# A change to a kernel

A Trainium2 kernel in raw Bass. Each change is traced through the code before it is run; then its result is given, and at the end why.

## The inputs

The reference program's inputs, by name, type and shape:

~~~text
x: float32 [8, 256, 128]
ctx_1024: float32 [8, 512, 128]
L0_attn_Wq: float32 [128, 128]
L0_attn_bq: float32 [128]
L0_attn_Wk: float32 [128, 128]
L0_attn_bk: float32 [128]
L0_attn_Wv: float32 [128, 128]
L0_attn_bv: float32 [128]
L0_attn_Wo: float32 [128, 128]
L0_attn_bo: float32 [128]
L0_xattn_Wq: float32 [128, 128]
L0_xattn_bq: float32 [128]
L0_xattn_Wk: float32 [128, 128]
L0_xattn_bk: float32 [128]
L0_xattn_Wv: float32 [128, 128]
L0_xattn_bv: float32 [128]
L0_xattn_Wo: float32 [128, 128]
L0_xattn_bo: float32 [128]
L0_ffn_router_w: float32 [8, 128]
L0_ffn_gate_w: float32 [8, 352, 128]
L0_ffn_up_w: float32 [8, 352, 128]
L0_ffn_down_w: float32 [8, 128, 352]
~~~

## The kernel

This version passes the check below. Parts that the changes do not touch are left out, as marked.

~~~python
from contextlib import ExitStack
import concourse.bass as bass
from concourse import mybir
F32 = mybir.dt.float32
F32R = mybir.dt.float32r
BF16 = mybir.dt.bfloat16
I32 = mybir.dt.int32
U32 = mybir.dt.uint32
ALU = mybir.AluOpType
ACT = mybir.ActivationFunctionType
AX = mybir.AxisListType
P = 128
# ... lines 13 to 18 stand in the diff
END = ("y2", "x2T", "lg", "ct")
PROJ = ("q2", "k2", "v2", "nq", "nk")
SELF = ("qk1", "v1", "s1", "p1T", "y1", "x1T")
TURN = ("T0", "T1", "aT")
SLOTS = {0: (("q2", "X"), ("k2", "Y")), 3: (("v2", "Y"), ("qk1", "X"), ("T0", "X")), 4: (("T1", "Y"), ("aT", "X"), ("worst", "Y")),
         5: (("s1", "Y"), ("v1", "X")), 6: (("y2", "X"),), 7: (("p1T", "Y"),), 8: (("nq", "X"),), 9: (("y1", "Y"),),
         10: (("x2T", "X"),), 11: (("nk", "Y"),), 12: (("lg", "X"),), 13: (("x1T", "Y"),), 14: (("ct", "X"),)}
ORDER = tuple(s for n in range(CH) for s in SLOTS.get(n, ()))
BANK = dict(ORDER)
SLOT = {step: n for n, steps in SLOTS.items() for step, _ in steps}
ASIDE = {"aT": 5, "x2": 8, "x1": 11, "outputs": 15}
LOOP = (2, 6)
def parts(i, B):
# ... lines 32 to 36 left out
        for step, bank in ORDER:
# ... lines 38 to 41 left out
def wait_apart(eng, w, sem, count):
    if isinstance(count, int):
        eng.wait_ge(sem, count)
        return
    eng.compute_val(count)
    eng.wait_ge(w["sem"], w["n"])
    eng.wait_ge(sem, count)
# ... lines 49 to 55 left out
    QT, NE = r["rank"].shape[1:]
    link(V.tensor_reduce(r["top"][:], logits, AX.X, ALU.max))
    for n in range(QT):
        last = V.scalar_tensor_tensor(r["rank"][:, n], logits[:, n], r["top"][:, n:n + 1], route["rank"], ALU.is_equal, ALU.mult)
    link(last)
    link(V.tensor_reduce(r["first"][:], r["rank"][:], AX.X, ALU.max))
    return V.tensor_tensor(r["chosen"][:], r["rank"][:], r["first"][:].unsqueeze(2).broadcast_to([P, QT, NE]), ALU.is_equal)
def count_chosen(mm, bank, r, w):
    NE = r["rank"].shape[2]
    first, second = r["chosen"][:, 0], r["chosen"][:, 1]
    earlier, ones = w["counting"][:, 0], w["counting"][:, 1]
# ... lines 67 to 72 left out
    QT, NE = r["rank"].shape[1:]
# ... lines 74 to 90 left out
def list_tiles(V, link, w):
    r, c = w["list"], w["route_consts"]
    NS, NE = r["past"].shape[1:]
    NT = r["over"].shape[2]
# ... lines 95 to 104 left out
    link(V.tensor_tensor(r["before"][:], r["tiles"][:], r["ends"][:], ALU.subtract))
# ... lines 106 to 111 left out
def fill_up(eng, w, experts_, tiles, filled_up):
    NE, NT = w["list"]["over"].shape[1:]
    for e in experts_:
        start = e * (NT + 1) * P
        row = eng.value_load(w["list"]["next_slot"][0:1, e:e + 1], min_val=start, max_val=start + (NT + 1 - tiles) * P)
        eng.dma_start(w["slots"][bass.ds(row, tiles * P)].rearrange("(n p) c -> p n c", p=P),
                      w["empty"][:].unsqueeze(1).broadcast_to([P, tiles, w["empty"].shape[1]])).then_inc(filled_up, 16)
ROUTE_LINKS = 7
def attention(nc, ctx, w, io):
    B, S, D = io["x"].shape
    SC = io["ctxT"].shape[1] // B
    QT, KT = S // P, SC // P
# ... lines 124 to 126 left out
    def number(step, i, back=0):
        if isinstance(i, int):
            return at[step, i - back]
        first = at[step, lo - back]
        each = at[step, lo + 1] - at[step, lo]
        return first + each * (i - lo)
# ... lines 133 to 138 left out
    def sb(name, shape, dt=F32):
        return ctx.enter_context(nc.sbuf_tensor(name, shape, dt))
    def sem(name):
        return ctx.enter_context(nc.semaphore(name))
# ... lines 143 to 156 left out
    st1 = sb("st1", [P, QT, 6])
    mv1 = sb("mv1", [P, QT, 2])
    ve1 = sb("ve1", [P, QT])
# ... lines 160 to 172 stand in the diff
    oS = sb("oS", [P, G, S])
    oT = sb("oT", [P, 2, S])
    rden = sb("rden", [P, S])
    rden_rows = sb("rden_rows", [P, QT, H])
    att_rows = sb("att_rows", [P, QT, E, H])
# ... lines 178 to 183 left out
    x2s = sb("x2s", [P, QT, D + 4])
    x2T = sb("x2T", [P, S])
    half = sb("half", [P, QT])
# ... lines 187 to 194 stand in the diff
    psO = ctx.enter_context(nc.psum_tensor("psO", [P, G, S], F32))
    psX = ctx.enter_context(nc.psum_tensor("psX", [P, 512], F32))
    psY = ctx.enter_context(nc.psum_tensor("psY", [P, 512], F32))
    ps = {"X": psX, "Y": psY}
    filled = {"X": sem("X_filled"), "Y": sem("Y_filled")}
    taken = {"X": sem("X_taken"), "Y": sem("Y_taken")}
    xT_in, xrow_in, ctx_in = sem("xT_in"), sem("xrow_in"), sem("ctx_in")
    xb_ready, rstd1_ready, x1b_ready, rstd2_ready = (
        sem(n) for n in ("xb_ready", "rstd1_ready", "x1b_ready", "rstd2_ready"))
    tokens_ready, routed, chosen_ready, slots_ready = (
        sem(n) for n in ("tokens_ready", "routed", "chosen_ready", "slots_ready"))
    next_ready, listed, filled_up = sem("next_slots_ready"), sem("listed"), sem("filled_up")
    half_set, rden_rows_ready = sem("half_set"), sem("rden_rows_ready")
    negmax_ready, shift_ready, rsum_ready = sem("negmax_ready"), sem("shift_ready"), sem("rsum_ready")
    t1_ready, st1_ready, mv1_ready, ve1_ready, x1_ready = (
        sem(n) for n in ("t1_ready", "st1_ready", "mv1_ready", "ve1_ready", "x1_ready"))
# ... lines 211 to 216 stand in the diff
    prod = sb("norm_products", [P, B])
    worst = sb("worst", [P, 1])
# ... lines 219 to 225 stand in the diff
        for i in range(-2, lo):
            one(i, i % 2, parts(i, B))
        with eng.Fori(0, (hi - lo) // 2) as r:
            for p in range(2):
                one(lo + p + 2 * r, p, parts(lo, B))
        for i in range(hi, B + 1):
            one(i, i % 2, parts(i, B))
    @block.sync
    def _(sp):
        for dst, src in w["first_loads"]:
            sp.dma_start(dst, src).then_inc(w["first_in"], 16)
        load_x = lambda b: sp.dma_start(xTb[:], io["xT"][:, bass.ds(b * S, S)]).then_inc(xT_in, 16)
        load_rows = lambda b: sp.dma_start(xrow[:], x_t[bass.ds(b, 1)].rearrange("b p t d -> p (b t) d")).then_inc(xrow_in, 16)
        load_ctx = lambda b: sp.dma_start(ctxb[:], io["ctxT"][:, bass.ds(b * SC, SC)]).then_inc(ctx_in, 16)
        load_x(0)
        load_rows(0)
        load_ctx(0)
        def one(i, p, steps):
# ... lines 244 to 252 stand in the diff
            if "y2" in steps and "T0" not in steps:
                sp.wait_ge(o_taken, 2 * i)
                if not isinstance(i, int) or i > 1:
                    sp.wait_ge(att_in, 16 * (i - 1))
                for j in range(J):
                    sp.dma_start(od[:, :, j], oS[32 * j:32 * j + 2 * E]).then_inc(o_out, 16)
            if isinstance(i, int) and i == 0:
                sp.wait_ge(w["empty_ready"], 2)
                for dst, src in w["background"]:
# ... lines 262 to 297 stand in the diff
        rounds(sp, one)
    @block.tensor
    def _(pe):
        def mm(out_, l, r, start=True, stop=True, **k):
            return nc.tensor.matmul(out_, l, r, start=start, stop=stop, **k)
        def step(name, i, p):
            bank = ps[BANK[name]]
            fill = number(name, i)
            if not isinstance(fill, int) or fill > 1:
                pe.wait_ge(taken[BANK[name]], fill - 1)
            if name == "qk1":
# ... lines 309 to 311 left out
            elif name == "v1":
                if isinstance(i, int) and i == -2:
                    pe.wait_ge(w["sem"], w["n"])
                    mm(psO[:, 0, 0:D], w["wv1T"], w["wo1"])
                    pe.wait_ge(bv_ready, 1)
                    mm(psO[:, 0, D:2 * D], bv_cols[:], w["wo1"]).then_inc(wvo_done, 1)
# ... lines 318 to 320 left out
            elif name == "s1":
                pe.wait_ge(taken[BANK["qk1"]], number("qk1", i))
# ... lines 323 to 329 left out
            elif name == "y1":
                pe.wait_ge(taken[BANK["v1"]], number("v1", i))
# ... lines 332 to 338 left out
            elif name == "q2":
                pe.wait_ge(taken[BANK["x1T"]], number("x1T", i, 1))
# ... lines 341 to 347 left out
            elif name == "nq":
                if isinstance(i, int) and i == -1:
                    pe.wait_ge(heads_ready, 1)
                pe.wait_ge(sq_ready, i + 2)
                last = mm(bank[:, 0:S], w["heads"][:], sq[:])
            elif name == "nk":
                pe.wait_ge(sk_ready, i + 2)
# ... lines 355 to 371 left out
            elif name == "aT":
                pe.wait_ge(taken[BANK["T1"]], number("T1", i))
# ... lines 374 to 378 left out
            else:
                pe.wait_ge(taken[BANK["x2T"]], number("x2T", i))
                for n in range(QT):
                    last = mm(bank[:, NE * n:NE * (n + 1)], x2T[:, n * P:(n + 1) * P], w["router"][:])
            last.then_inc(filled[BANK[name]], 1)
# ... lines 384 to 396 stand in the diff
            if c % 8 == 0 and (not isinstance(i, int) or i > 0):
                pe.wait_ge(o_taken, 2 * i - 1 + c // 8)
            pe.wait_ge(probs_ready, CH * i + c + 1)
            for j in range(J):
                last = mm(psO[32 * j:32 * j + 32, g, :], vaug[:, p, kt, G * g + j, :], p2[:, c % NP2, j * S:(j + 1) * S],
                          start=kt == 0, stop=kt == KT - 1, tile_position=(0, 32 * j), skip_group_check=True)
            last.then_inc(pv_done, 1)
        def one(i, p, steps):
            cross = not isinstance(i, int) or 0 <= i < B
            for c in range(CH):
                if cross and c + 1 < CH:
# ... lines 408 to 421 left out
    def _(act):
        def one(i, p, steps):
            cross = not isinstance(i, int) or 0 <= i < B
            for c in range(CH):
                if cross:
                    act.wait_ge(scores_done, CH * i + c + 1)
                    if c >= NP2 or not isinstance(i, int) or i > 0:
                        act.wait_ge(pv_done, CH * i + c + 1 - NP2)
                    nc.scalar.activation(p2[:, c % NP2, :], psS[:, c % 2, :], ACT.Exp, scale=SCALE,
                                         bias=-CEILING).then_inc(probs_ready, 1)
                if c == SLOT["qk1"] + 1 and "qk1" in steps:
                    bank = ps[BANK["qk1"]]
                    act.wait_ge(filled[BANK["qk1"]], number("qk1", i))
                    nc.scalar.activation(qkT1[:, 0, :], bank[:, 0:S], ACT.Identity, bias=w["bcol"][:, 0:1])
                    nc.scalar.activation(qkT1[:, 1, :], bank[:, S:2 * S], ACT.Identity,
                                         bias=w["bcol"][:, 1:2]).then_inc(taken[BANK["qk1"]], 1)
# ... lines 438 to 440 left out
                if c == SLOT["s1"] + 1 and "s1" in steps:
                    act.wait_ge(shift_ready, i + 3)
                    for n in range(QT):
                        last = nc.scalar.activation(p1[:, n, :], ps[BANK["s1"]][:, n * S:(n + 1) * S], ACT.Exp, scale=SCALE,
                                                    bias=shift1[:, n:n + 1], accum_out=sum1[:, n:n + 1])
                    last.then_inc(taken[BANK["s1"]], 1)
        for dst, src in w["loads"]:
            act.dma_start(dst, src).then_inc(w["sem"], 16)
        act.wait_ge(half_set, 1)
        nc.scalar.activation(warm[:], half[:, 0:1], ACT.Exp)
# ... lines 451 to 456 left out
    def _(dve):
        V = nc.vector
        def read(name, i):
            dve.wait_ge(filled[BANK[name]], number(name, i))
# ... lines 461 to 472 stand in the diff
                last = V.bn_stats(st[:, n, :], src[:, n, :])
            last.then_inc(st_ready, 1)
# ... lines 475 to 479 left out
            V.tensor_scalar(ve[:], mv[:, :, 1], LN_EPS, None, ALU.add).then_inc(ve_ready, 1)
        def outputs(half, count):
            dve.wait_ge(pv_done, count)
            V.tensor_copy(oS[:, 2 * half:2 * half + 2], psO[:, 2 * half:2 * half + 2]).then_inc(o_taken, 1)
# ... lines 484 to 497 stand in the diff
                bank = read(name, i)
                took(name, V.tensor_tensor(vaug[:, 1 - p, :, :, 0:E], bank[:].rearrange("p (t h e) -> p t h e", t=KT, h=H),
                                           w["bv2"][:].rearrange("p (h e) -> p h e", h=H).unsqueeze(1).broadcast_to([P, KT, H, E]),
                                           ALU.add))
            elif name == "v1":
                took(name, V.tensor_tensor(v1[:], read(name, i)[:, 0:QT * D].rearrange("p (t d) -> p t d", t=QT),
                                           wvo[:, 1:2].broadcast_to([P, QT, D]), ALU.add))
            elif name == "y2":
                bank = read(name, i)
                dve.wait_ge(x1b_ready, i)
                V.tensor_tensor(t2[:], bank[:, 0:QT * D].rearrange("p (t d) -> p t d", t=QT), x1b_of(i - 1), ALU.add).then_inc(t2_ready, 1)
                dve.wait_ge(t2_ready, i)
                dve.sem_inc(taken[BANK[name]], 1)
                statistics(t2, t2_ready, st2, st2_ready, mv2, mv2_ready, ve2, ve2_ready, i)
            elif name == "s1":
# ... lines 513 to 516 left out
                V.tensor_scalar(shift1[:], negmax1[:], SCALE, None, ALU.mult).then_inc(shift_ready, 1)
# ... lines 518 to 527 left out
            elif name == "y1":
                bank = read(name, i)
                dve.wait_ge(xb_ready, i + 3)
# ... lines 531 to 536 left out
                dve.sem_inc(taken[BANK[name]], 1)
                statistics(t1, t1_ready, st1, st1_ready, mv1, mv1_ready, ve1, ve1_ready, i + 3)
            elif name in ("T0", "T1"):
                n = int(name == "T1")
                T = read(name, i)[:].rearrange("p (h c) -> p h c", c=32)
                V.reciprocal(rden_rows[:, n, :], T[:, :, E]).then_inc(rden_rows_ready, 1)
# ... lines 543 to 545 left out
            elif name == "aT":
                V.tensor_copy(aT[:], read(name, i)[:, 0:S]).then_inc(aT_ready, 1)
                dve.wait_ge(aT_ready, i)
                dve.sem_inc(taken[BANK[name]], 1)
            elif name == "worst":
# ... lines 551 to 553 left out
                dve.sem_inc(taken[BANK[name]], 1)
                V.tensor_scalar(w["unbounded"][:], worst_all[:], 0.98 * (CEILING / SCALE) ** 2, 0.0,
                                ALU.is_le, ALU.is_equal).then_inc(w["decided"], 1)
            elif name in ("lg", "ct"):
# ... lines 558 to 563 left out
                if name == "lg":
                    choose(V, link, r, w["route_consts"], bank[:, 0:NE * QT].rearrange("p (t e) -> p t e", t=QT)).then_inc(chosen_ready, 1)
                    dve.sem_inc(taken[BANK[name]], 1)
                else:
# ... lines 568 to 570 left out
                    dve.sem_inc(taken[BANK[name]], 1)
# ... lines 572 to 578 left out
        def one(i, p, steps):
# ... lines 580 to 582 left out
            if isinstance(i, int) and i == B:
                V.tensor_tensor(prod[:], w["qnorm"][:], w["knorm"][:], ALU.mult).then_inc(norms_ready, 1)
                dve.wait_ge(norms_ready, 1)
                V.tensor_reduce(worst[:], prod[:], AX.X, ALU.max).then_inc(worst_ready, 1)
            for c in range(CH):
                if c == ASIDE["aT"] and "y2" in steps and "T0" not in steps:
# ... lines 589 to 591 left out
                    V.tensor_tensor(aT[:], oT[:, 0], rden[:], ALU.mult).then_inc(aT_ready, 1)
# ... lines 593 to 613 left out
        dve.wait_ge(w["sem"], w["n"])
        dve.wait_ge(w["first_in"], 16 * len(w["first_loads"]))
        V.tensor_scalar(bv_cols[:], w["route_consts"]["ones"], w["bcol"][:, 4:5], None, ALU.mult).then_inc(bv_ready, 1)
        V.tensor_copy(w["heads"][:], w["same_head"]).then_inc(heads_ready, 1)
# ... lines 618 to 621 left out
        steps = [0]
        def link(ins):
            steps[0] += 1
            ins.then_inc(listed, 1)
            dve.wait_ge(listed, steps[0])
        list_tiles(V, link, w)
    @block.gpsimd
    def _(pool):
        Q = nc.gpsimd
        def one(i, p, steps):
            if "qk1" in steps:
                pool.wait_ge(xrow_in, 16 * (i + 3))
                if not isinstance(i, int) or i > -2:
# ... lines 635 to 660 stand in the diff
                pool.wait_ge(x1_ready, i + 3)
                Q.tensor_tensor(x1b_of(i + 2), x1[:], w["bo2"][:].unsqueeze(1).broadcast_to([P, QT, D]), ALU.add).then_inc(x1b_ready, 1)
            if "y2" in steps:
                if isinstance(i, int) and i == B:
# ... lines 665 to 668 left out
                for n in range(QT):
                    Q.indirect_dma_start(out=w["slots"], out_offset=bass.IndirectOffsetOnAxis(ap=r["slot"][:, n:n + 1], axis=0),
                                         in_=x2s[:, n, :], in_offset=None).then_inc(w["scattered"], 16)
# ... lines 672 to 677 stand in the diff
        Q.iota(w["empty"][:, D:D + 4].bitcast(I32), [[0, 4]], base=B * S, channel_multiplier=1).then_inc(w["empty_ready"], 1)
        numbers = x2s[:, :, D:D + 4].bitcast(I32)
        Q.iota(numbers, [[P, QT], [0, 4]], base=0, channel_multiplier=1).then_inc(tokens_ready, 1)
        Q.iota(step_of_numbers[:], [[0, QT], [0, 4]], base=S, channel_multiplier=0)
        pool.wait_ge(w["sem"], w["n"])
        rounds(pool, one)
        pool.wait_ge(w["scattered"], 32 * B)
def exact_attention(nc, ctx, w, io):
    B, S, D = io["x"].shape
    SC = io["ctxT"].shape[1] // B
    QT, KT = S // P, SC // P
    CHUNKS, MAXIMA = G * KT, H * QT
    def sb(name, shape, dt=F32):
        return ctx.enter_context(nc.sbuf_tensor(name, shape, dt))
    def sem(name):
        return ctx.enter_context(nc.semaphore("e_" + name))
    ctxb = sb("e_ctxb", [P, SC])
    qsplit = sb("e_qsplit", [P, 2, S], F32R)
    ksplit = sb("e_ksplit", [P, 2, SC], F32R)
    kst = sb("e_kst", [P, G, SC], F32R)
    qst = sb("e_qst", [P, G, J, S], F32R)
# ... lines 699 to 714 left out
    NE = w["next_slot"].shape[1]
    r = routing_buffers(lambda name, shape, dt=F32: sb("e_" + name, shape, dt), QT, NE)
    x2T = sb("e_x2T", [P, S])
    half = sb("e_half", [P, QT])
    qd = nc.dram_tensor("e_q_parts", [2, P, S], F32).ap()
    kd = nc.dram_tensor("e_k_parts", [2, P, SC], F32).ap()
    md = nc.dram_tensor("e_m_parts", [H, 2, S], F32).ap()
    psS = ctx.enter_context(nc.psum_tensor("e_psS", [P, 2, J * S], F32))
# ... lines 723 to 728 left out
    took = {n: sem(n + "_taken") for n in names}
    ctx_in, kd_in, qd_in, md_in = sem("ctx_in"), sem("k_parts_out"), sem("q_parts_out"), sem("m_parts_out")
    kst_in, qst_in, mst_in = sem("kst_in"), sem("qst_in"), sem("m_rows_in")
    max_done, max_taken, scores_done, probs_ready, pv_done = (
        sem(n) for n in ("max_scores_done", "maximum_taken", "scores_done", "probs_ready", "pv_done"))
    o_taken, ve2_ready, rstd2_ready, x2_ready, step_done = (
        sem(n) for n in ("o_taken", "ve2_ready", "rstd2_ready", "x2_ready", "dve_step_done"))
# ... lines 736 to 738 left out
    def for_batches(eng, one, prepare=lambda: None, finish=lambda: None):
        eng.wait_ge(w["decided"], 1)
        flag = eng.value_load(w["unbounded"][0:1, 0:1], min_val=0, max_val=1)
        with eng.If(flag > 0):
            prepare()
            with eng.Fori(0, B) as b:
                eng.wait_ge(start, b + CLEARED)
                one(b)
# ... lines 747 to 752 stand in the diff
            sp.dma_start(ctxb[:], io["ctxT"][:, bass.ds(b * SC, SC)]).then_inc(ctx_in, 16)
            sp.wait_ge(took["k2"], b + 1)
            sp.dma_start(kd.rearrange("c p s -> p c s"), ksplit[:].bitcast(F32)).then_inc(kd_in, 16)
            sp.wait_ge(took["q2"], b + 1)
# ... lines 757 to 769 stand in the diff
            for j in range(J):
                r = 96 + E * j
                sp.dma_start(qst[r:r + 2, :, j, :].bitcast(F32),
                             md[G * j:G * j + G].rearrange("g r s -> r g s")).then_inc(mst_in, 16)
# ... lines 774 to 777 left out
        for_batches(sp, one, finish=finish)
    @block.tensor
    def _(pe):
        def mm(out_, l, r, start_=True, stop=True, **k):
            return nc.tensor.matmul(out_, l, r, start=start_, stop=stop, **k)
        def one(b):
            x1T_b = w["x1T"][:, bass.ds(b, 1)].rearrange("p b s -> p (b s)")
            pe.wait_ge(ctx_in, 16 * (b + 1))
            mm(psY[:], w["wk2"][:], ctxb[:]).then_inc(done["k2"], 1)
            mm(psX[:, 0:S], w["wq2"][:], x1T_b).then_inc(done["q2"], 1)
            pe.wait_ge(took["q2"], b + 1)
            for t in range(KT):
                last = mm(psX[:, t * D:(t + 1) * D], ctxb[:, t * P:(t + 1) * P], w["wv2"][:])
# ... lines 791 to 797 stand in the diff
                if n >= 2:
                    pe.wait_ge(max_taken, MAXIMA * b + n - 1)
                mm((psY, psX)[n % 2][:], qst[0:96, g, j, t * P:(t + 1) * P], kst[0:96, g, :]).then_inc(max_done, 1)
            pe.wait_ge(max_taken, MAXIMA * (b + 1))
            for t in range(QT):
                last = nc.tensor.transpose(psY[0:H, t * P:(t + 1) * P], m2[:, t].rearrange("p j g -> p (j g)"), w["ident"])
            last.then_inc(done["mT"], 1)
            pe.wait_ge(mst_in, 64 * (b + 1))
            for c in range(CHUNKS):
                g, kt = c // KT, c % KT
# ... lines 808 to 811 left out
                last.then_inc(scores_done, 1)
# ... lines 813 to 822 left out
            pe.wait_ge(took["T1"], b + 1)
# ... lines 824 to 826 left out
            pe.wait_ge(took["aT"], b + 1)
# ... lines 828 to 834 left out
            pe.wait_ge(took["x2T"], b + 1)
# ... lines 836 to 839 left out
            count_chosen(mm, psX, r, w).then_inc(done["ct"], 1)
        for_batches(pe, one)
    @block.scalar
    def _(act):
        def one(b):
            for c in range(CHUNKS):
                if c >= 2:
                    act.wait_ge(pv_done, CHUNKS * b + c - 1)
                act.wait_ge(scores_done, CHUNKS * b + c + 1)
                nc.scalar.activation(p2[:, c % 2, :], psS[:, c % 2, :], ACT.Exp, scale=SCALE).then_inc(probs_ready, 1)
        for_batches(act, one)
    @block.vector
    def _(dve):
        V = nc.vector
        def prepare():
            V.memset(kst[96:128].rearrange("p g s -> p (g s)").bitcast(F32), 1.0).then_inc(start, 1)
            V.memset(qst[:].rearrange("p g j s -> p (g j s)").bitcast(F32), 0.0).then_inc(start, 1)
            V.tensor_copy(w["next_slot"][:], w["route_consts"]["region"]).then_inc(start, 1)
        LINKS = 8 + ROUTE_LINKS
        def one(b):
# ... lines 860 to 867 left out
            def split(name, dst, bank, n, bias):
                read(name, bank)
                link(V.tensor_scalar(dst[:, 0, :], bank[:, 0:n], bias, None, ALU.add))
                V.scalar_tensor_tensor(dst[:, 1, :], bank[:, 0:n], bias, dst[:, 0, :].bitcast(F32),
                                       ALU.add, ALU.subtract).then_inc(took[name], 1)
            split("k2", ksplit, psY, SC, w["bcol"][:, 3:4])
            split("q2", qsplit, psX, S, w["bcol"][:, 2:3])
            V.tensor_tensor(vaug[:, :, :, 0:E], read("v2", psX)[:].rearrange("p (t h e) -> p t h e", t=KT, h=H),
                            w["bv2"][:].rearrange("p (h e) -> p h e", h=H).unsqueeze(1).broadcast_to([P, KT, H, E]),
                            ALU.add).then_inc(took["v2"], 1)
# ... lines 878 to 883 left out
            V.scalar_tensor_tensor(msplit[:, 1, :], psY[0:H, 0:S], -1.0, msplit[:, 0, :].bitcast(F32),
                                   ALU.mult, ALU.subtract).then_inc(took["mT"], 1)
            dve.wait_ge(pv_done, CHUNKS * (b + 1))
            V.tensor_copy(oS[:], psO[:]).then_inc(o_taken, 1)
            for n, (name, bank) in enumerate((("T0", psX), ("T1", psY))):
                T = read(name, bank)[:].rearrange("p (h c) -> p h c", c=32)
                link(V.reciprocal(rden[:, n, :], T[:, :, E]))
                V.tensor_tensor(att[:, n].rearrange("p e h -> p h e"), T[:, :, 0:E], rden[:, n, :].unsqueeze(2).broadcast_to([P, H, E]),
                                ALU.mult).then_inc(took[name], 1)
            V.tensor_copy(aT[:], read("aT", psX)[:, 0:S]).then_inc(took["aT"], 1)
# ... lines 894 to 901 left out
            V.tensor_scalar(ve2[:], mv2[:, :, 1], LN_EPS, None, ALU.add).then_inc(ve2_ready, 1)
# ... lines 903 to 906 left out
            V.tensor_copy(x2T[:], read("x2T", psX)[:, 0:S]).then_inc(took["x2T"], 1)
# ... lines 908 to 913 left out
        def finish():
            V.tensor_copy(w["list"]["next_slot"][:], w["next_slot"][0:1]).then_inc(next_ready, 1)
            steps = [0]
# ... lines 917 to 923 left out
    def _(pool):
        Q = nc.gpsimd
# ... lines 926 to 942 left out
def experts(nc, ctx, w, io):
    out = io["out"].rearrange("b s d -> (b s) d")
    NTOK, D = out.shape
    NT, NE, F = NTOK // P, w["gu"].shape[1], w["gu"].shape[2] // 2
# ... lines 947 to 949 left out
    def sb(name, shape, dt=F32):
        return ctx.enter_context(nc.sbuf_tensor(name, shape, dt))
    def sem(name):
        return ctx.enter_context(nc.semaphore(name))
# ... lines 954 to 983 left out
        sem(n) for n in ("st3_ready", "mv3_ready", "ve3_ready", "rstd3_ready", "y3_ready"))
# ... lines 985 to 1004 left out
    def _(dve):
        V = nc.vector
        V.memset(hid[:], 0.0).then_inc(hid_cleared, 1)
        def one(s, m, h):
# ... lines 1009 to 1014 left out
            if inside(s, 3):
                dve.wait_ge(rstd3_ready, s - 2)
                place, uses = place_of(m, h, 3)
# ... lines 1018 to 1021 left out
            if inside(s, 2):
                dve.wait_ge(y_done, s - 1)
                place, uses = place_of(m, h, 2)
                dve.wait_ge(xs_in[place], 16 * (uses + 1))
                V.tensor_tensor(t3[:, p], psY[:, p, 0:D], of(xs, s - 2)[:, 0:D], ALU.add).then_inc(t3_ready, 1)
# ... lines 1027 to 1031 left out
                V.tensor_scalar(ve3[:, p:p + 1], mv3[:, p, 1:2], LN_EPS, None, ALU.add).then_inc(ve3_ready, 1)
        pipeline(dve, one)
    @block.tensor
    def _(pe):
        def mm(out_, l, r, start=True, stop=True):
            return nc.tensor.matmul(out_, l, r, start=start, stop=stop)
        pe.wait_ge(w["background_in"], 16 * len(w["background"]))
        def turn(place, uses):
            pe.wait_ge(x_turn_in[place], 16 * (uses + 1))
            nc.tensor.transpose(psX[:, 0:P], x_turn[:, place, :], w["ident"]).then_inc(xT_done, 1)
# ... lines 1042 to 1117 left out
    def _(pool):
        nc.gpsimd.memset(half3[:], -0.5).then_inc(half_set, 1)
        pool.wait_ge(half_set, 1)
        def one(s, m, h):
# ... lines 1122 to 1125 left out
            if inside(s, 3):
                Q = nc.gpsimd
                place, uses = place_of(m, h, 3)
                if inside(s, 3 + RING):
                    pool.wait_ge(stored[place], 16 * uses)
                Q.tensor_copy(token[:, place:place + 1], of(xs, s - 3)[:, D:D + 1].bitcast(U32)).then_inc(token_ready, 1)
                wait_apart(pool, w, token_ready, s - 2)
                pool.wait_ge(y3_ready, s - 2)
                Q.indirect_dma_start(out=out, out_offset=bass.IndirectOffsetOnAxis(ap=token[:, place:place + 1], axis=0),
                                     in_=y3[:, place, :], in_offset=None, bounds_check=NTOK - 1,
                                     oob_is_err=False).then_inc(stored[place], 16)
# ... lines 1137 to 1139 left out
def decoder_layer(nc, x, xT, ctxT, first_weights, weights, bias_rows, gate_up, down, out):
    B, S, D = x.shape
    NT = B * S // P
    NE, F = down.shape[0], down.shape[1]
    NS = NT + NE - 1
    io = {"x": x, "xT": xT, "ctxT": ctxT, "out": out}
# ... lines 1146 to 1152 stand in the diff
            for into, name, n in parts_:
                into[name] = tile[:, at:at + n]
                at += n
            assert at == tile.shape[1]
        first_sb = sb("first_weights_sb", [P, first_weights.shape[1]])
        weights_sb = sb("weights_sb", [P, weights.shape[1]])
# ... lines 1159 to 1165 stand in the diff
        w["qnorm"], w["knorm"] = sb("qnorm", [P, B]), sb("knorm", [P, B])
        w["x1b"] = sb("x1b", [P, B, S // P, D])
        w["x1T"] = sb("x1T", [P, B, S])
# ... lines 1169 to 1175 left out
        w["slots"] = nc.dram_tensor("slots", [(NE * (NT + 1) + 1) * P, D + 4], F32).ap()
# ... lines 1177 to 1188 left out
        w["sem"] = whole.enter_context(nc.semaphore("weights_in"))
# ... lines 1190 to 1197 left out
def _laid_out(x, ctx_1024, **inputs):
    import numpy as np
    plain = np.ascontiguousarray
    B, S, D = x.shape
    NE, F, _ = inputs["L0_ffn_gate_w"].shape
    NT = B * S // P
    out = {"x": plain(x), "xT": plain(x.reshape(B * S, D).T), "ctxT": plain(ctx_1024.reshape(-1, D).T)}
    W = lambda layer, n: inputs[f"L0_{layer}_W{n}"]
    b = lambda layer, n: inputs[f"L0_{layer}_b{n}"]
    gate_up = np.concatenate([inputs["L0_ffn_gate_w"], inputs["L0_ffn_up_w"]], axis=1)
# ... lines 1208 to 1224 stand in the diff
              np.tile(np.arange(NE) * (NT + 1), (P, 1)),
              np.tile(np.arange(NE, 0, -1), (P, 1)),
              np.ones((P, NE)),
              np.tile(np.arange(NT) * P, (P, 1)),
              np.tile(np.arange(NT + NE - 1), (P, 1))), axis=1)
    out["bias_rows"] = np.concatenate([b("attn", "o"), b("xattn", "v"), b("xattn", "o")])
    return out
def kernel(**inputs):
    import numpy as np
# ... lines 1234 to 1243 left out
~~~

## The check

Each version is built for the chip and then run in the instruction-level simulator with its race detector on. The run must end, and the outputs must be finite and agree with the reference within bounds. A version can fail by a data race, a semaphore race, a deadlock, NaN or inf, wrong values, a read of memory that it has not written, or a refusal by the build. The simulator fills memory that was never written with NaN and refuses most reads of bytes that still belong to an earlier tile.

## Change 1, to the kernel above

~~~diff
--- before.py
+++ after.py
@@ -13,6 +13,11 @@
 LN_EPS = 1e-5
 H, E = 16, 8
 G, J = 4, 4
+NP = 3
+K_PARTS = (0, 1, 2, 0, 1, 2, 0, 1)
+Q_PARTS = (0, 0, 0, 1, 1, 1, 2, 2)
+NTERM = len(K_PARTS)
+U = H // 2
 SCALE = 1.0 / float(E) ** 0.5
 CEILING = 30.0
 CH = 16
@@ -160,13 +165,14 @@
     rstd1 = sb("rstd1", [P, QT])
     x1 = sb("x1", [P, QT, D])
     ctxb = sb("ctxb", [P, SC])
-    qsplit = sb("qsplit", [P, 2, S], F32R)
-    ksplit = sb("ksplit", [P, 2, SC], F32R)
-    sq = sb("sq", [P, S], F32R)
-    sk = sb("sk", [P, SC], F32R)
-    kst = sb("kst", [P, 2, G, SC], F32R)
-    qrep = sb("qrep", [P, G, S])
-    qst = sb("qst", [P, 2, G, J, S], F32R)
+    qsplit = sb("qsplit", [P, NP, S], BF16)
+    ksplit = sb("ksplit", [P, NP, SC], BF16)
+    qrest = sb("qrest", [P, S])
+    krest = sb("krest", [P, SC])
+    sq = sb("sq", [P, S], BF16)
+    sk = sb("sk", [P, SC], BF16)
+    kst = sb("kst", [P, 2, U, SC], BF16)
+    qst = sb("qst", [P, 2, U, 2, S], BF16)
     vaug = sb("vaug", [P, 2, KT, H, 32])
     NP2 = 4
     p2 = sb("p2", [P, NP2, J * S])
@@ -187,8 +193,8 @@
     warm = sb("warm_exp", [P, 1])
     NE = w["next_slot"].shape[1]
     r = routing_buffers(sb, QT, NE)
-    qd = nc.dram_tensor("q_parts", [2, P, S], F32).ap()
-    kd = nc.dram_tensor("k_parts", [2, P, SC], F32).ap()
+    qd = nc.dram_tensor("q_parts", [2, NTERM, P // 2, S], BF16).ap()
+    kd = nc.dram_tensor("k_parts", [2, NTERM, P // 2, SC], BF16).ap()
     step_of_numbers = sb("step_of_numbers", [P, QT, 4], I32)
     od = nc.dram_tensor("outputs_and_sums", [2 * E, G, J, S], F32).ap()
     psS = ctx.enter_context(nc.psum_tensor("psS", [P, 2, J * S], F32))
@@ -211,6 +217,7 @@
     t2_ready, st2_ready, mv2_ready, ve2_ready, x2_ready = (
         sem(n) for n in ("t2_ready", "st2_ready", "mv2_ready", "ve2_ready", "x2_ready"))
     qhigh_ready, khigh_ready, rden_ready = sem("qhigh_ready"), sem("khigh_ready"), sem("rden_ready")
+    qmid_ready, kmid_ready, qlow_ready, klow_ready = (sem(n) for n in ("qmid_ready", "kmid_ready", "qlow_ready", "klow_ready"))
     o_out, att_in, aT_ready = sem("outputs_out"), sem("outputs_in"), sem("aT_ready")
     bv_ready, wvo_done, wvo_ready = sem("bv_cols_ready"), sem("wvo_done"), sem("wvo_ready")
     norms_ready, worst_ready, worst_all_ready = sem("norm_products_ready"), sem("worst_ready"), sem("worst_of_all_ready")
@@ -219,7 +226,8 @@
     worst_all = sb("worst_all", [1, 1])
     sq_ready, sk_ready = sem("sq_ready"), sem("sk_ready")
     heads_ready, vaug_cleared = sem("heads_ready"), sem("vaug_cleared")
-    kd_in, qd_in, kst_in, qrep_in, qst_ready = (sem(n) for n in ("kd_in", "qd_in", "kst_in", "qrep_in", "qst_ready"))
+    kd_in, qd_in, kst_in, qst_in, qst_cleared = (sem(n) for n in ("kd_in", "qd_in", "kst_in", "qst_in", "qst_cleared"))
+    PARTS_IN = 16 * 2 * NP
     scores_done, probs_ready, pv_done, o_taken = (sem(n) for n in ("scores_done", "probs_ready", "pv_done", "o_taken"))
     block = ctx.enter_context(nc.Block())
     def rounds(eng, one):
@@ -244,9 +252,8 @@
             if "qk1" in steps and (not isinstance(i, int) or i > -2):
                 sp.wait_ge(filled[BANK["v1"]], number("v1", i, 1))
                 load_x(i + 2)
-                if isinstance(i, int) and i < 0:
-                    sp.wait_ge(xb_ready, i + 2)
-                    load_rows(i + 2)
+                sp.wait_ge(xb_ready, i + 2)
+                load_rows(i + 2)
             if isinstance(i, int) and i == B:
                 sp.wait_ge(next_ready, 1)
                 fill_up(sp, w, range(NE // 2), QT + 1, filled_up)
@@ -262,36 +269,40 @@
                     sp.dma_start(dst, src).then_inc(w["background_in"], 16)
             if "k2" in steps:
                 q = 1 - p
-                for n in (number("k2", i), number("q2", i), 64 * (i + 1), 16 * (i + 2), CH * i, 64 * i, i - 1, number("v2", i)):
+                for n in (i + 2, PARTS_IN * (i + 2), 16 * (i + 1), 32 * (i + 1), CH * i, 64 * i, i - 1, number("v2", i)):
                     sp.compute_val(n)
                 if not isinstance(i, int) or i >= 0:
-                    sp.wait_ge(kst_in, 64 * (i + 1))
-                    sp.wait_ge(qrep_in, 64 * (i + 1))
-                sp.wait_ge(taken[BANK["q2"]], number("q2", i))
-                sp.dma_start(qd.rearrange("c p s -> p c s"), qsplit[:].bitcast(F32)).then_inc(qd_in, 16)
-                sp.wait_ge(taken[BANK["k2"]], number("k2", i))
-                sp.dma_start(kd.rearrange("c p s -> p c s"), ksplit[:].bitcast(F32)).then_inc(kd_in, 16)
+                    sp.wait_ge(qst_in, 32 * (i + 1))
+                sp.wait_ge(qlow_ready, i + 2)
+                for half in range(2):
+                    for part in range(NP):
+                        here = [t for t in range(NTERM) if Q_PARTS[t] == part]
+                        sp.dma_start(qd[half, here[0]:here[-1] + 1].rearrange("t p s -> p t s"),
+                                     qsplit[64 * half:64 * half + 64, part:part + 1, :].broadcast_to([64, len(here), S])).then_inc(qd_in, 16)
+                if not isinstance(i, int) or i >= 0:
+                    sp.wait_ge(kst_in, 16 * (i + 1))
+                sp.wait_ge(klow_ready, i + 2)
+                for half in range(2):
+                    for first in range(0, NTERM, NP):
+                        n = min(NP, NTERM - first)
+                        sp.dma_start(kd[half, first:first + n].rearrange("t p s -> p t s"),
+                                     ksplit[64 * half:64 * half + 64, 0:n, :]).then_inc(kd_in, 16)
             if "y2" in steps and "T0" not in steps:
                 sp.wait_ge(o_out, 64 * i)
                 if not isinstance(i, int) or i > 1:
                     sp.wait_ge(aT_ready, i - 1)
                 sp.dma_start(oT[:], od.rearrange("(n e) g j s -> (e g j) n s", n=2)).then_inc(att_in, 16)
-            if "qk1" in steps and (not isinstance(i, int) or i >= 0):
-                sp.wait_ge(xb_ready, i + 2)
-                load_rows(i + 2)
             if "k2" in steps:
-                sp.wait_ge(qd_in, 16 * (i + 2))
-                if not isinstance(i, int) or i >= 0:
-                    sp.wait_ge(qst_ready, i + 1)
-                for c in range(4):
-                    sp.dma_start(qrep[32 * c:32 * c + 32],
-                                 qd[c // 2].rearrange("(g r) s -> r g s", g=G)).then_inc(qrep_in, 16)
-                sp.wait_ge(kd_in, 16 * (i + 2))
+                sp.wait_ge(qd_in, PARTS_IN * (i + 2))
+                if isinstance(i, int) and i == -1:
+                    sp.wait_ge(qst_cleared, 1)
                 if not isinstance(i, int) or i >= 1:
                     sp.wait_ge(scores_done, CH * i)
-                for c in range(4):
-                    sp.dma_start(kst[32 * c:32 * c + 32, q].bitcast(F32),
-                                 kd[c % 2].rearrange("(g r) s -> r g s", g=G)).then_inc(kst_in, 16)
+                for half in range(2):
+                    sp.dma_start(qst[64 * half:64 * half + 64, q, :, half, :],
+                                 qd[half].rearrange("t (e u) s -> (t e) u s", u=U)).then_inc(qst_in, 16)
+                sp.wait_ge(kd_in, PARTS_IN * (i + 2))
+                sp.dma_start(kst[:, q], kd.rearrange("h t (e u) s -> (h t e) u s", u=U)).then_inc(kst_in, 16)
                 if not isinstance(i, int) or i + 2 < B:
                     sp.wait_ge(filled[BANK["v2"]], number("v2", i))
                     load_ctx(i + 2)
@@ -384,13 +395,15 @@
         def scores(i, p, c):
             g, kt = c // KT, c % KT
             if c == 0:
-                pe.wait_ge(kst_in, 64 * (i + 1))
-                pe.wait_ge(qst_ready, i + 1)
+                pe.wait_ge(kst_in, 16 * (i + 1))
+                pe.wait_ge(qst_in, 32 * (i + 1))
             if c >= 2 or not isinstance(i, int) or i > 0:
                 pe.wait_ge(probs_ready, CH * i + c - 1)
             for jj in range(J // 2):
-                last = mm(psS[:, c % 2, jj * 2 * S:(jj + 1) * 2 * S], kst[:, p, g, kt * P:(kt + 1) * P],
-                          qst[:, p, g, 2 * jj:2 * jj + 2, :])
+                u = J // 2 * g + jj
+                for n in range(P // 32):
+                    last = mm(psS[32 * n:32 * n + 32, c % 2, jj * 2 * S:(jj + 1) * 2 * S],
+                              kst[:, p, u, kt * P + 32 * n:kt * P + 32 * n + 32], qst[:, p, u], tile_position=(0, 32 * n))
             last.then_inc(scores_done, 1)
         def times_v(i, p, c):
             g, kt = c // KT, c % KT
@@ -461,12 +474,11 @@
             return ps[BANK[name]]
         def took(name, ins):
             ins.then_inc(taken[BANK[name]], 1)
-        def split(name, i, dst, n, bias, high_ready):
+        def split(name, i, dst, rest, n, bias, high_ready):
             bank = read(name, i)
             V.tensor_scalar(dst[:, 0, :], bank[:, 0:n], bias, None, ALU.add).then_inc(high_ready, 1)
             dve.wait_ge(high_ready, i + 2)
-            took(name, V.scalar_tensor_tensor(dst[:, 1, :], bank[:, 0:n], bias, dst[:, 0, :].bitcast(F32),
-                                              ALU.add, ALU.subtract))
+            took(name, V.scalar_tensor_tensor(rest[:], bank[:, 0:n], bias, dst[:, 0, :], ALU.add, ALU.subtract))
         def statistics(src, src_ready, st, st_ready, mv, mv_ready, ve, ve_ready, count):
             dve.wait_ge(src_ready, count)
             for n in range(QT):
@@ -484,14 +496,14 @@
         def step(name, i, p):
             if name == "k2":
                 if not isinstance(i, int) or i >= 0:
-                    dve.wait_ge(kd_in, 16 * (i + 1))
+                    dve.wait_ge(kd_in, PARTS_IN * (i + 1))
                     dve.wait_ge(sk_ready, i + 1)
-                split("k2", i, ksplit, SC, w["bcol"][:, 3:4], khigh_ready)
+                split("k2", i, ksplit, krest, SC, w["bcol"][:, 3:4], khigh_ready)
             elif name == "q2":
                 if not isinstance(i, int) or i >= 0:
-                    dve.wait_ge(qd_in, 16 * (i + 1))
+                    dve.wait_ge(qd_in, PARTS_IN * (i + 1))
                     dve.wait_ge(sq_ready, i + 1)
-                split("q2", i, qsplit, S, w["bcol"][:, 2:3], qhigh_ready)
+                split("q2", i, qsplit, qrest, S, w["bcol"][:, 2:3], qhigh_ready)
             elif name == "v2":
                 if not isinstance(i, int) or i > 0:
                     dve.wait_ge(pv_done, CH * i)
@@ -635,26 +647,25 @@
                     pool.wait_ge(t1_ready, i + 2)
                 Q.tensor_tensor(xb[:], xrow[:], w["bo1"][:].unsqueeze(1).broadcast_to([P, QT, D]), ALU.add).then_inc(xb_ready, 1)
             if "k2" in steps:
+                pool.wait_ge(taken[BANK["q2"]], number("q2", i))
+                Q.tensor_copy(qsplit[:, 1, :], qrest[:]).then_inc(qmid_ready, 1)
+                wait_apart(pool, w, qmid_ready, i + 2)
+                Q.tensor_tensor(qsplit[:, 2, :], qrest[:], qsplit[:, 1, :], ALU.subtract).then_inc(qlow_ready, 1)
+                pool.wait_ge(taken[BANK["k2"]], number("k2", i))
+                Q.tensor_copy(ksplit[:, 1, :], krest[:]).then_inc(kmid_ready, 1)
+                wait_apart(pool, w, kmid_ready, i + 2)
+                Q.tensor_tensor(ksplit[:, 2, :], krest[:], ksplit[:, 1, :], ALU.subtract).then_inc(klow_ready, 1)
                 if not isinstance(i, int) or i >= 0:
                     for name in ("nq", "nk"):
                         pool.wait_ge(filled[BANK[name]], number(name, i, 1))
-                pool.wait_ge(khigh_ready, i + 2)
-                Q.tensor_tensor(sk[:], ksplit[:, 0, :].bitcast(F32), ksplit[:, 0, :].bitcast(F32), ALU.mult).then_inc(sk_ready, 1)
-                pool.wait_ge(qhigh_ready, i + 2)
-                Q.tensor_tensor(sq[:], qsplit[:, 0, :].bitcast(F32), qsplit[:, 0, :].bitcast(F32), ALU.mult).then_inc(sq_ready, 1)
+                Q.tensor_tensor(sk[:], ksplit[:, 0, :], ksplit[:, 0, :], ALU.mult).then_inc(sk_ready, 1)
+                Q.tensor_tensor(sq[:], qsplit[:, 0, :], qsplit[:, 0, :], ALU.mult).then_inc(sq_ready, 1)
             if "y2" in steps:
                 if not isinstance(i, int) or i > 1:
                     pool.wait_ge(w["scattered"], 32 * (i - 1))
                     Q.tensor_tensor(numbers, numbers, step_of_numbers[:], ALU.add).then_inc(tokens_ready, 1)
                 pool.wait_ge(ve2_ready, i)
                 Q.tensor_tensor(rstd2[:], ve2[:], half[:], ALU.pow).then_inc(rstd2_ready, 1)
-            if "k2" in steps:
-                pool.wait_ge(qrep_in, 64 * (i + 2))
-                if not isinstance(i, int) or i >= 1:
-                    wait_apart(pool, w, scores_done, CH * i)
-                for j in range(J):
-                    last = Q.tensor_scalar(qst[:, 1 - p, :, j, :], qrep[:], w["place"][:, j:j + 1], 1.0, ALU.mult, ALU.mult)
-                last.then_inc(qst_ready, 1)
             if "qk1" in steps:
                 pool.wait_ge(ve1_ready, i + 3)
                 Q.tensor_tensor(rstd1[:], ve1[:], half[:], ALU.pow).then_inc(rstd1_ready, 1)
@@ -672,6 +683,7 @@
         def x1b_of(b):
             return w["x1b"][:, bass.ds(b, 1)].rearrange("p b t d -> p (b t) d")
         Q.memset(half[:], -0.5).then_inc(half_set, 1)
+        Q.memset(qst[:].rearrange("p b u h s -> p (b u h s)").bitcast(F32), 0.0).then_inc(qst_cleared, 1)
         Q.memset(vaug[:, :, :, :, 2 * E:32], 0.0).then_inc(vaug_cleared, 1)
         Q.memset(vaug[:, :, :, :, E:2 * E], 1.0).then_inc(vaug_cleared, 1)
         Q.memset(w["empty"][:, 0:D], 0.0).then_inc(w["empty_ready"], 1)
@@ -747,6 +759,8 @@
             eng.wait_ge(start, B + CLEARED)
             finish()
     block = ctx.enter_context(nc.Block())
+    def rows_of(parts, j):
+        return parts.rearrange("(h e g m) s -> h m e g s", h=2, e=E, g=G)[j % 2, j // 2]
     @block.sync
     def _(sp):
         def one(b):
@@ -757,13 +771,14 @@
             sp.dma_start(qd.rearrange("c p s -> p c s"), qsplit[:].bitcast(F32)).then_inc(qd_in, 16)
             sp.wait_ge(kd_in, 16 * (b + 1))
             for c, part in enumerate((0, 1, 0)):
-                sp.dma_start(kst[32 * c:32 * c + 32].bitcast(F32), kd[part].rearrange("(g r) s -> r g s", g=G)).then_inc(kst_in, 16)
+                for j in range(J):
+                    r = 32 * c + E * j
+                    sp.dma_start(kst[r:r + E].bitcast(F32), rows_of(kd[part], j)).then_inc(kst_in, 16)
             sp.wait_ge(qd_in, 16 * (b + 1))
             for c, part in enumerate((0, 0, 1)):
                 for j in range(J):
                     r = 32 * c + E * j
-                    sp.dma_start(qst[r:r + E, :, j, :].bitcast(F32),
-                                 qd[part].rearrange("(g r) s -> r g s", g=G)[E * j:E * j + E]).then_inc(qst_in, 16)
+                    sp.dma_start(qst[r:r + E, :, j, :].bitcast(F32), rows_of(qd[part], j)).then_inc(qst_in, 16)
             sp.wait_ge(took["mT"], b + 1)
             sp.dma_start(md, msplit[:].bitcast(F32)).then_inc(md_in, 16)
             sp.wait_ge(md_in, 16 * (b + 1))
@@ -791,7 +806,7 @@
             last.then_inc(done["v2"], 1)
             pe.wait_ge(took["k2"], b + 1)
             pe.wait_ge(took["v2"], b + 1)
-            pe.wait_ge(kst_in, 48 * (b + 1))
+            pe.wait_ge(kst_in, 192 * (b + 1))
             pe.wait_ge(qst_in, 192 * (b + 1))
             for n in range(MAXIMA):
                 g, j, t = n // (J * QT), n // QT % J, n % QT
@@ -1146,7 +1161,7 @@
     with ExitStack() as whole:
         def sb(name, shape, dt=F32):
             return whole.enter_context(nc.sbuf_tensor(name, shape, dt))
-        w = {"heads": sb("heads", [P, P], F32R)}
+        w = {"heads": sb("heads", [P, P], BF16)}
         route = {}
         def columns(tile, parts_):
             at = 0
@@ -1159,7 +1174,7 @@
         rows_sb = sb("bias_rows_sb", [P, bias_rows.shape[0]])
         columns(first_sb, [(w, "wq1", D), (w, "wk1", D), (w, "bcol", 5), (w, "ident", P)])
         columns(weights_sb, [(w, n, D) for n in ("wv1T", "wo1", "wq2", "wk2", "wv2", "wo2")]
-                + [(w, "router", NE), (w, "same_head", P), (w, "place", J), (route, "earlier", P), (route, "ones", P),
+                + [(w, "router", NE), (w, "same_head", P), (route, "earlier", P), (route, "ones", P),
                    (route, "region", NE), (route, "region_tile", NE), (route, "rank", NE), (route, "ones8", NE), (route, "steps", NT), (route, "tile", NS)])
         columns(rows_sb, [(w, "bo1", D), (w, "bv2", D), (w, "bo2", D)])
         w["route_consts"] = route
@@ -1208,17 +1223,19 @@
     out["gate_up"] = plain(gate_up.transpose(2, 0, 1))
     out["down"] = plain(inputs["L0_ffn_down_w"].transpose(0, 2, 1))
     p = np.arange(P)
+    half, element, pair = p // (P // 2), p // U % E, p % U
+    by_pair = (2 * pair + half) * E + element
     f32 = lambda *a: [x.astype(np.float32) for x in a]
     out["first_weights"] = np.concatenate(
         [W("attn", "q"), W("attn", "k")]
-        + [b(*n)[:, None] for n in (("attn", "q"), ("attn", "k"), ("xattn", "q"), ("xattn", "k"), ("attn", "v"))]
+        + [b("attn", "q")[:, None], b("attn", "k")[:, None], b("xattn", "q")[by_pair, None], b("xattn", "k")[by_pair, None],
+           b("attn", "v")[:, None]]
         + f32(np.eye(P)), axis=1)
     out["weights"] = np.concatenate(
-        [W("attn", "v").T, W("attn", "o"), W("xattn", "q"), W("xattn", "k"), W("xattn", "v"),
+        [W("attn", "v").T, W("attn", "o"), W("xattn", "q")[:, by_pair], W("xattn", "k")[:, by_pair], W("xattn", "v"),
          W("xattn", "o").reshape(H, E, D).transpose(1, 0, 2).reshape(D, D),
          inputs["L0_ffn_router_w"].T]
-        + f32(p[:, None] // E == p[None, :] // E,
-              p[:, None] % 32 // E == np.arange(J)[None, :],
+        + f32(by_pair[:, None] // E == by_pair[None, :] // E,
               p[:, None] < p[None, :],
               np.ones((P, P)),
               np.tile(np.arange(NE) * (NT + 1) * P, (P, 1)),
~~~

### Trace

1. Hunks in order.
- Constants `NP`, `K_PARTS`, `Q_PARTS`, `NTERM`=8, `U`=8.
- SBUF: qsplit/ksplit become 3-part BF16; new qrest/krest; sq/sk become BF16; kst is [P,2,8,SC] and qst [P,2,8,2,S]; qrep goes.
- DRAM: qd/kd become [2,8,64,·] BF16.
- Semaphores: qmid/kmid/qlow/klow_ready, qst_in and qst_cleared arrive; qrep_in and qst_ready leave. PARTS_IN=96.
- sync: load_rows moves up; qd, kd, qst and kst DMAs are rewritten.
- tensor: each score matmul becomes four column tiles.
- vector: split writes rest; new kd_in/qd_in counts.
- gpsimd: mid/low parts added, qst build removed, qst memset added.
- exact path: `rows_of`, kst_in 192.
- heads BF16, place removed, by_pair permutation of weights and biases.

2. Sizes. `psY[:]` receives `w["wk2"]` times `ctxb`, and `bank[:, S:2 * S]` fits 512 columns, so the shapes fit S=256, SC=512, P=D=128. Old bytes per partition: 2048+4096+1024+2048+16384+4096+32768=62464. New: 1536+3072+1024+2048+512+1024+16384+16384=41984. Space shrinks.

3. Do the DMA counts match PARTS_IN? For q, each half has three parts with `here` = 0..2, 3..5, 6..7, so six DMAs and 96. For k, `first` = 0, 3, 6 with n = 3, 3, 2, again six and 96. Term contents: q gets 0,0,0,1,1,1,2,2 and k gets 0,1,2,0,1,2,0,1, as the tuples say. Each `here` is contiguous, so the slice is exact. Only q2·k2 is missing, around 2^-36 relative, harmless.

4. Do rows line up on loading? A projection row is p = 64*half + 8*element + pair. `"t (e u) s -> (t e) u s"` has t stride 64S = 8·(8S), so it merges into 64 rows; destination `qst[64*half:..., q, :, half, :]` is [64,8,256]. For kd, h stride 8·64·SC merges too, giving [128,8,512] into `kst[:, q]`. Each destination steps partitions in dim 0 only. Matching rows hold matching (half, term, element).

5. Does the score land on the right head? u = 2g+jj, columns jj*512 + half*256, head = 2u+half = 4g+2jj+half. `vaug[..., G*g+j, :]` uses p2 columns j*S with j = 2jj+half. Equal. The off-diagonal half of qst must be zero: `Q.memset(qst...)` writes every byte and no DMA touches the off-diagonal blocks.

6. Is that memset ordered before DMA and PE? sp at i=-1 has `sp.wait_ge(qst_cleared, 1)`, then DMAs increment qst_in, and PE waits `qst_in, 32*(i+1)`. At i=0 that is 32. Later trips follow on the same sp stream. Memset width: 8192 BF16 elements become 4096 fp32 through bitcast, an even count at a rearranged contiguous view. The size-changing bitcast is a builder feature with no printed precedent.

7. Are the matmul tiles legal? Output psS partitions 32n, `tile_position=(0, 32*n)`, K=128, M=32, N=512 fp32, one bank. The same form stands in times_v. Each has start and stop true; the PSUM page of the Trainium skill puts the bits cleared by a first matmul in its bank and quadrants only, so four tiles in different quadrants do not disturb one another. The increment sits on the last matmul; the TensorE page says matmuls complete in program order.

8. Buffer reuse, kst/qst. Round -1 has p=1, q=0, and round 0 scores read p=0. Round 0 fills q=1. Round 1 fills q=0 after `scores_done >= 16`, all of round 0. Round i generally waits CH*i. Closed, for both tensors, since the wait precedes both loads.

9. Reuse of qd/kd. Rewriting qd waits `qst_in, 32*(i+1)` and kd waits `kst_in, 16*(i+1)`: at i=0 these are 32 and 16, exactly the totals of round -1. Loads wait 96*(i+2) for each, so the full count of all six; nothing from the next round can have contributed, because sp itself waits first.

10. Reuse of qsplit and qrest. DVE in round i waits `qd_in, 96*(i+1)` and `sq_ready, i+1`. qd DMAs come after `qlow_ready, i+1`, and qlow comes after the pool's qmid wait, so both pool reads of qrest are finished. The pool's new write to part 1 follows `taken[q2]`, which DVE increments after that same qd_in wait. The k side has kd_in and sk_ready. The pool read of part 1 after writing it is guarded by `wait_apart(..., qmid_ready, i + 2)`.

11. The khigh/qhigh waits left the pool. Is reading part 0 for sk ordered? `taken[k2]` rides on scalar_tensor_tensor, before which DVE waited high_ready. Yes. Overwriting sk/sq still follows the filled waits for nq and nk of the previous round.

12. Can the moved load_rows deadlock? sp round i waits `xb_ready, i+2`, produced at the head of pool round i-1. Pool round i then waits `xrow_in, 16*(i+3)`, which sp now gives before its k2 block. Had load_rows stayed below, sp would wait for qlow_ready from a pool blocked on xrow_in; the move prevents this. Round 0: counts are 48 for xrow_in and 2 for xb_ready. A middle round, i=3: xb_ready 5, xrow_in 96. After the last qk1 round nothing is loaded and nothing waits.

13. Other cycles: pool round i needs t1_ready i+2 (DVE round i-1) and taken q2/k2 (DVE slot 0 of round i). DVE slot 0 needs qd_in and kd_in of round i-1. sp then issues the oT load before DVE's ASIDE at 5, after klow_ready, which needs only slot 0. No loop. ve2_ready comes later at slot 6, after the pool's k2 block in pool order; DVE before slot 6 needs nothing from beyond that block. The order of DVE's aside code is partly left out.

14. Names: `for half in range(2)` is local to sync's `one`, which uses no half tile. `w["place"]` is dropped in both columns and array, in the same position; its only printed reader is removed.

15. Engine rules. Pool reads qrest, qsplit in SBUF only. DVE has a single PSUM tensor input with a BF16 SBUF second. DMAs have equal BF16 dtypes on both sides, so no cast on HWDGE. Matmuls with heads are BF16 with BF16.

16. Norm bound: BF16 rounding of the high part and of its square costs at most about 0.6% per norm, 1.2% in the product, both before squaring.

17. Exact path: p = 64h+8e+2g+m, head = 4g+2m+h, `[j % 2, j // 2]` selects h, m. Shape [8,4,SC] meets `kst[r:r+E]`. Twelve DMAs give 192. Biases and weight columns share by_pair; same_head uses by_pair on both axes. Any kst_in wait in left-out lines of this path cannot be judged.

18. Weighing: no fault found. The riskiest new access is the DMA into half of qst beside the memset zeros, closed by `sp.wait_ge(qst_cleared, 1)` and PE's `qst_in` wait; next is the pool's qrest read, closed by `taken[BANK["q2"]]`. The forecast is that the version passes, with residual doubt on the bitcast and left-out lines.

Verdict before the run: it passes the check (chance of passing: 83 in 100).

### Result

The version passed the check.

## Why change 1 passed

A near version deadlocked:

~~~text
DeadlockException: Deadlock detected!
simulate(): machine quiescent with 40 timeline(s) still parked — deadlock:
  core 0 I-2426: parked on SemWait { wait: SyncWait { sync_type: semaphore, id: 164, ant_name: Some("scores_done"), wait_mode: sem_ge_imm, wait_value: Some(11), wait_reg: None }, receive_overhead_ns: 4 }
  core 0 I-2972: parked on SemWait { wait: SyncWait { sync_type: semaphore, id: 106, ant_name: Some("X_filled"), wait_mode: sem_ge_imm, wait_value: Some(10), wait_reg: None }, receive_overhead_ns: 7 }
[cut]
~~~

From that version to this one:

~~~diff
--- before.py
+++ after.py
@@ -253,7 +253,6 @@
                 sp.wait_ge(filled[BANK["v1"]], number("v1", i, 1))
                 load_x(i + 2)
-                if isinstance(i, int) and i < 0:
-                    sp.wait_ge(xb_ready, i + 2)
-                    load_rows(i + 2)
+                sp.wait_ge(xb_ready, i + 2)
+                load_rows(i + 2)
             if isinstance(i, int) and i == B:
                 sp.wait_ge(next_ready, 1)
@@ -294,7 +293,4 @@
                     sp.wait_ge(aT_ready, i - 1)
                 sp.dma_start(oT[:], od.rearrange("(n e) g j s -> (e g j) n s", n=2)).then_inc(att_in, 16)
-            if "qk1" in steps and (not isinstance(i, int) or i >= 0):
-                sp.wait_ge(xb_ready, i + 2)
-                load_rows(i + 2)
             if "k2" in steps:
                 sp.wait_ge(qd_in, PARTS_IN * (i + 2))
~~~

The place most easily broken is the sync queue's order against the Pool. In round i the Pool opens with `pool.wait_ge(xrow_in, 16 * (i + 3))`, and only later raises qlow_ready and klow_ready. Sync now waits for both in its k2 block. So `load_rows(i + 2)` must be issued before `sp.wait_ge(qlow_ready, i + 2)`; the unconditional `load_rows(i + 2)` in the first "qk1" block does that.

The near version loaded rows there only for `i < 0`, and for `i >= 0` after the k2 waits. In round 0 the Pool needs xrow_in 48, while only rows 0 and 1 were requested, which gives 32. The third load stands behind `qlow_ready` 2, which that same Pool round must give.

The message names no pair on this cycle. Its scores_done wait for 11 fits the Scalar engine in round 0 at c = 10: likely PE had given 10 score groups and then stood at nq in slot 8, on `pe.wait_ge(sq_ready, i + 2)`, also from the blocked Pool. X_filled 10 is likely a reader of that missing nq.

The old kernel could load late because sync waited for DVE's `taken` counts, which do not need that Pool round. The rule comes from the code: each queue meets its waits in order.

On a chip. No chip run of this version is shown, and a pass in the simulator leaves that open.

The trace in hindsight. The forecast was right. Step 12 decided it: it named the exact cycle that the near version hit, and its counts recompute: 48 and 2 for round 0, 96 and 5 for round 3. Step 13 closed the other cycles, partly on DVE and PE lines left out. The byte totals 62464 and 41984, the 96 per upload, 32 and 16 per load, and 192 on the exact path also hold. The run settles step 6's doubt about the size-changing bitcast, and that the build takes the new tiles and access patterns. The doubt in step 17 about unseen waits of the exact path stays open unless the check's inputs take that branch, which the result does not show.

To carry over. When work moves to another engine and a queue gains a wait on it, list what that engine waits for earlier in the same round, and check that the queue issues those loads before its new wait.
